# A change to a kernel

A Trainium2 kernel in raw Bass. Each change is traced through the code before it is run; then its result is given, and at the end why.

## The inputs

From the reference program:

~~~python
kernel_name = 'mk_conv_preact_d1_conv_nchw192_ee3bb5'
~~~

The reference program's inputs, by name, type and shape:

~~~text
x: float32 [8, 192, 128, 128]
L0_conv_Wi: float32 [64, 192]
L0_conv_bi: float32 [64]
L0_conv_W_ih: float32 [192, 64]
L0_conv_W_hh: float32 [192, 64]
L0_conv_b_ih: float32 [192]
L0_conv_b_hh: float32 [192]
L0_conv_Wo: float32 [192, 64]
L0_conv_bo: float32 [192]
~~~

## The kernel

This version passes the check below. Parts that the changes do not touch are left out, as marked.

~~~python
import concourse.bass as bass
from concourse import mybir
from contextlib import ExitStack
def gru_scan_2d_kernel(nc: bass.Bass, x, wi_t, bi, w_ih_t, w_hh_t, b_ih, b_hh, wo_t, bo,
                       avg_part, sel_low, sel_high_a, sel_high_b, out):
    fp32 = mybir.dt.float32
    ALU = mybir.AluOpType
    ACT = mybir.ActivationFunctionType
    B, C, HH, WW = x.shape
    D = wi_t.shape[1]
    P = 128
    EPS = 1e-5
    PX = HH * WW
    PAIRS = B // 2
    T = WW
    N2 = 2 * HH
    HALF = WW // 2
    TILE = 512
    ROWS = TILE // WW
    TILES = PX // TILE
    XW = 3 * TILE
    BW = 16
    NB = WW // BW
    CLOW = P
    CHIGH = C - CLOW
    SPART = C * PX // P
    CHUNK = 768
    CPI = SPART // CHUNK
    CHUNKS = 2 * CPI
    BNF = CHUNK // 2
    NSTAT = 2 * CPI
    N_WEIGHT_LOADS = 6 + 2 * (7 + 3 * 4)
    WSLOTS = 9
    SXS = 6
    XPS = 3
    XFS = 3
    HSLOTS = 10
    BLOCKS = TILES // 2
    TSLOTS = 16
    EDGE = 32
    assert 2 * CHUNKS == T and CHIGH == D == 64 and HH == WW == P
    x_px = x.rearrange("b c h w -> b c (h w)")
    out_px = out.rearrange("b c h w -> b c (h w)")
    x_flat = x.rearrange("b c h w -> b (c h w)").rearrange("b (p m) -> b p m", p=P)
    seq_next = nc.dram_tensor("seq_next", [P, NB, HH, BW], fp32).ap()
    ident_dram = nc.dram_tensor("ident_dram", [D, D], fp32).ap()
    hsum_last = [nc.dram_tensor(f"hsum_last{i}", [P, NB, HH, BW], fp32).ap() for i in range(2)]
    S_GROUPS, S_MEANS, S_CHANNELS, S_ROOT, S_BIAS = (64, 65), 66, 67, 68, 69
    EXTRA_STATS = (16, 28, 40, 52)
    stats_at = {}
    for t in range(2, CHUNKS):
        for place in range(3 if t in EXTRA_STATS else 2):
            stats_at[t, place] = (len(stats_at) // 2, len(stats_at) % 2)
    assert len(stats_at) == 2 * CHUNKS
    PROJECT_FROM = 71
    project_at = {PROJECT_FROM + 7 * m // 4: m for m in range(TILES)}
    project_ends = {t if t + 1 in project_at else t + 1: m for t, m in project_at.items()}
    project_tile = [j if k == 0 else TILES - 1 - j for j in reversed(range(TILES // 2)) for k in range(2)]
    UNITS = 3 * TILES
    finish_tile_of = [j if k == 0 else TILES - 1 - j for j in range(TILES // 2) for k in range(2)]
    FIRST_UNIT_AT = 6
    ACT_UNITS_UNTIL = 69
    unit_at = {t: t - FIRST_UNIT_AT for t in range(FIRST_UNIT_AT, ACT_UNITS_UNTIL)}
    N_ACT = len(unit_at)
    N_DVE = UNITS - N_ACT
    crowded = [t for t in project_at][2::3]
    for t in range(PROJECT_FROM, T):
        if len(unit_at) < UNITS and (t not in project_at or t in crowded):
            unit_at[t] = len(unit_at)
    assert len(unit_at) == UNITS and max(project_ends) < T and max(unit_at) + 2 < T and N_ACT % 3 == 0
    last_unit_at = {t: t - FIRST_UNIT_AT for t in range(FIRST_UNIT_AT, FIRST_UNIT_AT + UNITS)}
    def units_of(g):
        return last_unit_at if g + 1 == PAIRS else unit_at
    def act_units(g):
        return UNITS if g + 1 == PAIRS else N_ACT
    x_back_at, hsum_back_at, out_at = [], [], []
    for g in range(PAIRS):
        unit_step = {u: t for t, u in units_of(g).items()}
        x_back_at.append({unit_step[3 * n] - 4: n for n in range(TILES)})
        hsum_back_at.append({unit_step[6 * q] - 5: q for q in range(TILES // 2)})
        out_at.append({unit_step[3 * n + 2] + 1: n for n in range(TILES)})
    x_next_at = {t - 4: m for t, m in project_at.items()}
    seq_out_at = {t + 1: m // 2 for t, m in project_ends.items() if m % 2 == 1}
    SQUARES = (64, 32, 16, 0)
# ... lines 85 to 89 left out
    def square_pieces(k):
        p = SQUARES[k]
        q = SQUARES[k - 1] if k else HH
        pieces = [(slice(p // BW, q // BW), slice(p, HH))]
        if k:
            pieces.append((slice(q // BW, NB), slice(p, q)))
        return pieces
    BORDER = [(slice(1, NB), slice(8, 16)), (slice(0, 1), slice(16, HH)), (slice(0, 1), slice(0, 16)),
              (slice(1, NB), slice(0, 8))]
    BORDER_STEPS = [(120, 124), (T, 120), (T, T), (T, T)]
    FIRST_BORDER_AT = 125
    clear_at = {}
    for k, at in ((0, 101), (1, 117), (2, 124)):
# ... lines 103 to 107 left out
    CLEARS = len(clear_at) + len(BORDER)
# ... lines 109 to 112 left out
    DUOS = BLOCKS // 2
    duos = [[tuple(order[2 * n:2 * n + 2]) for n in range(DUOS)] for order in block_order]
    assert [second_home[j] for j in block_order[1][:7]] == list(range(WSLOTS, WSLOTS + 7))
    FIRST_CLEARS = [(DUOS, 7 * XW, NB * HH * BW), (DUOS + 1, 0, 2 * XW), (DUOS + 2, 2 * XW, 4 * XW),
                    (DUOS + 3, 4 * XW, 6 * XW), (DUOS + 4, 6 * XW, 7 * XW)]
    SX_FREE_AT = DUOS + 5
    ctx = ExitStack()
    with ctx:
        def sb(name, shape, dt=fp32):
            return ctx.enter_context(nc.sbuf_tensor(name, shape, dt))
        def sem(name):
            return ctx.enter_context(nc.semaphore(name))
# ... lines 125 to 162 left out
        same = [[first_rstd_w[:, (2 * k + m) * P:(2 * k + m + 1) * P] for m in range(2)] for k in range(2)]
# ... lines 164 to 172 left out
        at = (XPS + XFS) * XW
# ... lines 174 to 181 left out
        at = (XPS + XFS) * XW
        xe += [work[:, at + s * XW:at + (s + 1) * XW].rearrange("p (k n) -> p k n", k=3) for s in range(2)]
        xe += [seq[:, 0, EDGE:HH, :].rearrange("p r w -> p (r w)").rearrange("p (k n) -> p k n", k=3)]
        XE_XF = XPS + NB - 1
        XE_HS = XE_XF + XFS
# ... lines 187 to 198 left out
        bank = [ctx.enter_context(nc.psum_tensor(f"bank{i}", [P, TILE], fp32)) for i in range(8)]
# ... lines 200 to 208 left out
        w_loaded = sem("w_loaded")
        w_zeroed = sem("w_zeroed")
        w_ready = sem("w_ready")
        block_loaded = [sem(f"block_loaded{i}") for i in range(WSLOTS + HSLOTS)]
        block_counted = sem("block_counted")
        first_dve = sem("first_dve")
        first_pe = sem("first_pe")
        first_root = sem("first_root")
        same_made = sem("same_made")
        same_ready = sem("same_ready")
        duo_crossing = sem("duo_crossing")
        duo_projected = sem("duo_projected")
        seq_by_act = sem("seq_by_act")
        seq_by_dve = sem("seq_by_dve")
        sx_loaded = [sem(f"sx_loaded{i}") for i in range(SXS)]
        sx_used = sem("sx_used")
        xp_loaded = [sem(f"xp_loaded{i}") for i in range(XPS)]
        xp_used = sem("xp_used")
        high_ready = sem("high_ready")
        straight_ready = sem("straight_ready")
        staged = sem("staged")
        stage_stored = [sem(f"stage_stored{i}") for i in range(2)]
        seq_fetched = [sem(f"seq_fetched{i}") for i in range(3)]
        border_fetched = [sem(f"border_fetched{i}") for i in range(4)]
        hsum_dumped = [sem(f"hsum_dumped{i}") for i in range(3)]
        border_dumped = [sem(f"border_dumped{i}") for i in range(4)]
        hsum_cleared = sem("hsum_cleared")
        hs_loaded = [sem(f"hs_loaded{i}") for i in range(2)]
        xf_loaded = [sem(f"xf_loaded{i}") for i in range(XFS)]
        xf_stored = [sem(f"xf_stored{i}") for i in range(XFS)]
        unit_ready = sem("unit_ready")
        unit_begun = sem("unit_begun")
        ident_zeroed = sem("ident_zeroed")
        ident_written = sem("ident_written")
        ident_loaded = sem("ident_loaded")
        unit_added = sem("unit_added")
        unit_finished = sem("unit_finished")
# ... lines 246 to 267 left out
        NSD = 16
        NSP = 3
        NFD = 15
        NFP = 3
        ACT_PARTS = (4, 2)
        DVE_PARTS = (0, 2)
        def first_parts(per, n):
            return per[0] * min(n, DUOS) + per[1] * max(n - DUOS, 0)
        def state_before(g, t):
            return (T + 1) * g + t + 1
        def units_by_act(g, u):
            return N_ACT * (g - 1) + min(u, act_units(g))
        def units_by_dve(g, u):
            return N_DVE * (g - 1) + max(u - act_units(g), 0)
# ... lines 282 to 294 left out
        def as_pair(buf, c):
            return buf.rearrange("p (s d) -> p s d", d=2) if c == 0 else buf.rearrange("p (d b w) -> p d b w", d=2, b=NB)
        def rows_of(i):
            first = ROWS * i
            if first < HALF:
                return slice(2 * first, 2 * (first + ROWS) - 1, 2)
            top = 2 * (T - 1 - first) + 1
            low = top - 2 * ROWS
            return slice(top, low if low >= 0 else None, -2)
        def rows_among_eight(i):
            return slice(0, 2 * ROWS - 1, 2) if ROWS * i < HALF else slice(2 * ROWS - 1, None, -2)
        def eight_rows(q):
            return slice(2 * ROWS * q, 2 * ROWS * (q + 1))
        def columns(rows, side):
            v = rows.rearrange("p b r (w s) -> p r b w s", s=2)
            return v[:, :, :, :, 0] if side == 0 else v[:, :, ::-1, ::-1, 1]
        def natural(ps, side):
            return ps.rearrange("p (r s b w) -> p r s b w", r=ROWS, s=2, b=NB)[:, :, side]
        def blocked(ps, side):
            return ps.rearrange("p (b r w s) -> p r b w s", b=NB, r=ROWS, s=2)[:, :, :, :, side]
        def half(tile, side):
            rows = tile.rearrange("p (r w) -> p r w", r=ROWS)
            rows = rows[:, :, 0:HALF] if side == 0 else rows[:, :, WW - 1:HALF - 1:-1]
            return rows.rearrange("p r (b w) -> p r b w", b=NB)
        LOW = slice(0, D)
        HIGH = slice(D, P)
        HALVES = (LOW, HIGH)
        def image_lanes(g, a, n):
            return (LOW, HIGH)[a], (LOW, HIGH)[1 - a if 3 * n < act_units(g) else a]
        def unit_bias(u):
            return bo_high[:, 0:1] if u % 3 == 2 else bo_unit[:, u % 3:u % 3 + 1]
        def first_out(k, a, lower):
            lanes = HALVES[lower if a == 0 else 1 - lower]
            ps = first_ps[2 * (k % 3) + a][lanes, :]
            return lanes, ps.rearrange("p (b r w) -> p b r w", b=NB, r=ROWS)
        def first_rows(image, n, a, lower):
            return rows_of(duos[image][n][a] + (TILES // 2) * lower)
        block = ctx.enter_context(nc.Block())
        @block.sync
        def _(sp):
            def load_x(tile, pair, i, loaded):
                px = slice(i * TILE, (i + 1) * TILE)
                images = slice(2 * pair, 2 * pair + 2)
                sp.dma_start(tile[:, 0:2, :], x_px[images, 0:CLOW, px].rearrange("b c n -> c b n")).then_inc(loaded, 16)
                for k in range(2):
                    sp.dma_start(tile[k * D:(k + 1) * D, 2, :], x_px[2 * pair + k, CLOW:C, px]).then_inc(loaded, 16)
            def load_chunk(pair, n):
                k = CHUNKS * (pair - 1) + n
                if n >= SXS:
                    sp.wait_ge(sx_used, k - SXS + 1)
                elif pair == 1:
                    sp.wait_ge(duo_projected, SX_FREE_AT)
                else:
                    sp.wait_ge(xp_used, TILES * (pair - 1))
                src = x_flat[2 * pair + n % 2, :, n // 2 * CHUNK:(n // 2 + 1) * CHUNK]
                sp.dma_start(sx[:, k % SXS, :], src).then_inc(sx_loaded[k % SXS], 16)
            def load_next_x(pair, m):
                k = TILES * (pair - 1) + m
                if m < XPS:
                    sp.wait_ge(sx_used, CHUNKS * pair)
                else:
                    sp.wait_ge(xp_used, k - XPS + 1)
                load_x(xp[:, k % XPS], pair, project_tile[m], xp_loaded[k % XPS])
            def store_seq(pair, q):
                k = TILES // 2 * (pair - 1) + q
                sp.wait_ge(staged, 2 * (k + 1))
                rows = eight_rows(TILES // 2 - 1 - q)
                sp.dma_start(seq_next[:, :, rows, :], stage[:, k % 2]).then_inc(stage_stored[k % 2], 16)
            def fetch_seq(g, k):
                for c in range(2):
                    sp.wait_ge(x_z_ready[c], T * g + grown_at[k] + 1)
                stored = TILES // 2 * g + TILES // 2 - SQUARES[k] // (2 * ROWS)
                for a in range(2):
                    sp.wait_ge(stage_stored[a], 16 * ((stored + 1 - a) // 2))
                for blocks, rows in square_pieces(k):
                    sp.dma_start(seq[:, blocks, rows, :], seq_next[:, blocks, rows, :]).then_inc(seq_fetched[k], 16)
            def dump_hsum(g, k):
                for c in range(2):
                    sp.wait_ge(h_added[c], T * g + grown_at[k] + 1)
                for blocks, rows in square_pieces(k):
                    sp.dma_start(hsum_last[g % 2][:, blocks, rows, :], hsum[:, blocks, rows, :])\
                      .then_inc(hsum_dumped[k], 16)
            def fetch_border(g, i):
                for c in range(2):
                    sp.wait_ge(x_z_ready[c], T * g + BORDER_STEPS[i][c])
                stored = TILES // 2 * (g + 1) - (i == 0)
                for a in range(2):
                    sp.wait_ge(stage_stored[a], 16 * ((stored + 1 - a) // 2))
                blocks, rows = BORDER[i]
                sp.dma_start(seq[:, blocks, rows, :], seq_next[:, blocks, rows, :]).then_inc(border_fetched[i], 16)
            def dump_border(g, i):
                for c in range(2):
                    sp.wait_ge(h_added[c], T * g + BORDER_STEPS[i][c])
                blocks, rows = BORDER[i]
                sp.dma_start(hsum_last[g % 2][:, blocks, rows, :], hsum[:, blocks, rows, :])\
                  .then_inc(border_dumped[i], 16)
            def load_hsum(g, q):
                k = TILES // 2 * (g - 1) + q
                if q == 0:
                    for a in range(3):
                        sp.wait_ge(hsum_dumped[a], 16 * len(square_pieces(a)) * g)
                    for i in range(4):
                        sp.wait_ge(border_dumped[i], 16 * g)
                if k >= 2:
                    sp.wait_ge(unit_ready, 6 * (k - 1))
                sp.dma_start(hs[:, k % 2], hsum_last[(g - 1) % 2][:, :, eight_rows(q), :]).then_inc(hs_loaded[k % 2], 16)
            def load_x_again(g, n):
                k = TILES * (g - 1) + n
                if k >= XFS:
                    sp.wait_ge(xf_stored[k % XFS], 32 * (k // XFS))
                i = finish_tile_of[n]
                px = slice(i * TILE, (i + 1) * TILE)
                for a in range(2):
                    src = x_px[2 * (g - 1) + a, :, px].rearrange("(k c) n -> c k n", k=3)
                    sp.dma_start(xf[image_lanes(g, a, n)[1], k % XFS], src).then_inc(xf_loaded[k % XFS], 16)
            def store_out(g, n):
                k = TILES * (g - 1) + n
                s = k % XFS
                sp.wait_ge(unit_added, units_by_act(g, 3 * (n + 1)))
                if units_by_dve(g, 3 * (n + 1)):
                    sp.wait_ge(unit_finished, units_by_dve(g, 3 * (n + 1)))
                i = finish_tile_of[n]
                px = slice(i * TILE, (i + 1) * TILE)
                for a in range(2):
                    dst = out_px[2 * (g - 1) + a, :, px].rearrange("(k c) n -> c k n", k=3)
                    sp.dma_start(dst, xf[image_lanes(g, a, n)[0], s]).then_inc(xf_stored[s], 16)
            def load_last(i):
# ... lines 422 to 424 left out
                elif s < XPS:
                    sp.wait_ge(xp_used, TILES * (PAIRS - 1))
                elif s < XE_XF:
                    for c in range(2):
# ... lines 429 to 495 left out
        def _(pool):
# ... lines 497 to 502 left out
            def inverse_root(g):
                pool.wait_ge(half_ready, 1)
                pool.wait_ge(stat_dve, NSD * (g - 1) + 6)
                pool.tensor_tensor(sm[:, 5, :], sm[:, 0, :], minus_half[:, :], ALU.pow).then_inc(stat_root, 1)
            def clear(blocks, rows):
                pool.memset(hsum[:, blocks, rows, :], 0.0).then_inc(hsum_cleared, 1)
            def clear_border(g, i):
                pool.wait_ge(border_dumped[i], 16 * g)
                clear(*BORDER[i])
            def make_v(g, t, c):
                pool.wait_ge(z_ready[c], T * g + t + 1)
                pool.tensor_tensor(v[:, c, :], z[:, c, :], h[:, c, (t + 1) % 2, :], ALU.mult).then_inc(v_ready[c], 1)
            def add_h(g, t, c):
                pool.wait_ge(h_ready[c], state_before(g, t + 1))
                if T * g + t + c > 0:
                    pool.wait_ge(h_added[1 - c], T * g + t + c)
                px = pair_of(hsum, c, t)
                pool.tensor_tensor(px, px, as_pair(h[:, c, t % 2, :], c), ALU.add).then_inc(h_added[c], 1)
# ... lines 521 to 527 left out
            for g in range(PAIRS):
# ... lines 529 to 535 left out
                if g > 0:
                    for i in (0, 2, 3):
                        clear_border(g, i)
                pool.wait_ge(hsum_cleared, len(FIRST_CLEARS) + CLEARS * g)
                add_h(g, 0, 0)
                make_v(g, 2, 1)
# ... lines 542 to 550 left out
                for t in range(4, T):
# ... lines 552 to 557 left out
                    if g + 1 < PAIRS and t in clear_at:
                        k, blocks, rows = clear_at[t]
                        pool.wait_ge(hsum_dumped[k], 16 * len(square_pieces(k)) * (g + 1))
                        clear(blocks, rows)
        @block.scalar
        def _(act):
            act.wait_ge(w_zeroed, 1)
            def load(dst, src):
                act.dma_start(dst, src).then_inc(w_loaded, 16)
# ... lines 567 to 600 left out
            def project_first():
                for image in range(2):
                    act.wait_ge(first_dve, NFD * (image + 1))
                    for n in range(DUOS):
                        act.wait_ge(duo_projected, DUOS * image + n + 1)
                        for a in range(2 if image == 0 else 1):
                            for lower in range(2):
                                lanes, ps = first_out(DUOS * image + n, a, lower)
                                act.activation(seq[HALVES[1 - image], :, first_rows(image, n, a, lower), :], ps,
                                               ACT.Identity, bias=bseq_first[lanes, image:image + 1])\
                                   .then_inc(seq_by_act, 1)
            def project_next(pair, m):
                k = TILES * (pair - 1) + m
                s = k // 2 % 2
                act.wait_ge(xp_used, k + 1)
                if m % 2 == 0 and k >= 4:
                    act.wait_ge(stage_stored[s], 16 * (k // 4))
# ... lines 618 to 630 left out
            def add_bias(g, u):
                k = TILES * (g - 1) + u // 3
                act.wait_ge(unit_ready, UNITS * (g - 1) + u + 1)
                act.activation(xf[:, k % XFS, u % 3, :], unit_ps[:, :], ACT.Identity, bias=unit_bias(u))\
                   .then_inc(unit_added, 1)
            def gate_r(g, t, c):
                act.wait_ge(pre_r[c], T * g + t + 1)
                act.activation(r[:, c, :], rx_ps[c][:, 0:N2], ACT.Sigmoid, bias=brz[:, 0:1]).then_inc(r_ready[c], 1)
            def gate_z(g, t, c):
                act.wait_ge(pre_z[c], T * g + t + 1)
                act.activation(z[:, c, :], z_ps[c][:, 0:N2], ACT.Sigmoid, bias=brz[:, 1:2]).then_inc(z_ready[c], 1)
            def gate_n(g, t, c):
                act.wait_ge(t2_ready[c], T * g + t + 1)
                act.activation(hn_ps[c][:, 0:N2], r[:, c, :], ACT.Tanh, bias=bih[:, 2:3]).then_inc(n_ready[c], 1)
            def scan(g):
                for t in range(T):
                    gate_r(g, t, 0)
                    gate_z(g, t, 0)
                    gate_r(g, t, 1)
                    gate_n(g, t, 0)
                    gate_z(g, t, 1)
                    gate_n(g, t, 1)
                    if g > 0 and t in units_of(g) and units_of(g)[t] < act_units(g):
                        add_bias(g, units_of(g)[t])
                    if g + 1 < PAIRS and t in project_ends:
                        project_next(g + 1, project_ends[t])
            def store_last(i):
                s = i % TSLOTS
                act.wait_ge(x_finished, i + 1)
                px = slice(i * TILE, (i + 1) * TILE)
                images = slice(2 * (PAIRS - 1), 2 * PAIRS)
                act.dma_start(out_px[images, 0:CLOW, px].rearrange("b c n -> c b n"), xe[s][:, 0:2, :])\
                   .then_inc(xe_stored[s], 16)
                for k in range(2):
                    act.dma_start(out_px[2 * (PAIRS - 1) + k, CLOW:C, px], xe[s][k * D:(k + 1) * D, 2, :])\
                       .then_inc(xe_stored[s], 16)
# ... lines 667 to 675 left out
        def _(pe):
            pe.wait_ge(w_loaded, 16 * N_WEIGHT_LOADS)
            def group_means(g):
                pe.wait_ge(stat_dve, NSD * (g - 1) + 2)
                pe.matmul(stat_ps[:, 0:2], s_avg[:, :], mv[:, :, 0], start=True, stop=True).then_inc(stat_pe, 1)
            def channel_stats(g):
                pe.wait_ge(stat_dve, NSD * (g - 1) + 5)
                pe.matmul(stat_ps[:, 8:10], s_low[:, :], mv[:, 0, :], start=True, stop=True)
                pe.matmul(stat_ps[:, 10:12], s_low[:, :], mv[:, 1, :], start=True, stop=True)
                pe.matmul(stat_ps[:, 12:14], s_ha[:, :], mv[:, 0, :], start=True, stop=False)
                pe.matmul(stat_ps[:, 12:14], s_hb[:, :], mv[:, 1, :], start=False, stop=True).then_inc(stat_pe, 1)
            def mean_bias(g):
                pe.wait_ge(stat_dve, NSD * (g - 1) + 12)
                pe.matmul(stat_ps[:, 16:17], wi_high[:, :], sm[:, 8, 2:3], start=True, stop=False,
                          skip_group_check=True)
                pe.matmul(stat_ps[HIGH, 16:17], wi_low[:, :], sm[:, 8, 0:1], start=False, stop=True,
                          skip_group_check=True)
                pe.matmul(stat_ps[LOW, 16:17], wi_low[:, :], sm[:, 8, 1:2], start=False, stop=True,
                          skip_group_check=True).then_inc(stat_pe, 1)
            def make_same():
                pe.wait_ge(w_ready, 5)
                sel = (s_low[:, :], sel_both)
                for k in range(2):
                    for m in range(2):
                        at_col = (2 * k + m) * P
                        last = pe.matmul(same_ps[:, at_col:at_col + P], sel[k], sel[m], start=True, stop=True,
                                         skip_group_check=True)
                last.then_inc(same_made, 1)
            def first_group_means(image, of, to):
                pe.wait_ge(same_ready, 2)
                pe.wait_ge(first_dve, NFD * image + (2 if of == 0 else 5))
                for m in range(2):
                    for k in range(2):
                        last = pe.matmul(stat_ps[:, to + m:to + m + 1], same[k][m], mv[:, k, of:of + 1], start=k == 0,
                                         stop=k == 1, skip_group_check=True)
                last.then_inc(first_pe, 1)
            def first_mean_bias(image):
                pe.wait_ge(first_dve, NFD * image + 12)
                for k in range(2):
                    to = stat_ps[HALVES[k], 16:17]
                    pe.matmul(to, wi_low[:, :], sm[:, 8, 0:1], start=True, stop=False, skip_group_check=True)
                for k in range(2):
                    to = stat_ps[HALVES[k], 16:17]
                    last = pe.matmul(to, wi_high[HALVES[k], HALVES[1 - k]], sm[HALVES[k], 8, 1:2], start=False,
                                     stop=True, skip_group_check=True)
                last.then_inc(first_pe, 1)
            def first_phase(image, n, phase):
                k = DUOS * image + n
                tile = [home[block_home[image][j]] for j in duos[image][n]]
                if phase == 0 and k >= 3:
                    pe.wait_ge(seq_by_act, first_parts(ACT_PARTS, k - 2))
                    if first_parts(DVE_PARTS, k - 2):
                        pe.wait_ge(seq_by_dve, first_parts(DVE_PARTS, k - 2))
                if phase == 2:
                    pe.wait_ge(duo_crossing, k + 1)
                for side in range(2):
                    for a in range(2):
                        for lower in range(2):
                            out_lanes = HALVES[lower if a == 0 else 1 - lower]
                            if phase == 1:
                                lanes = HALVES[lower]
                                weights, px = w_high[image][lanes, HALVES[1 - lower]], tile[a][lanes, 2, :]
                            else:
                                lanes = HALVES[lower if phase == 0 else 1 - lower]
                                weights, px = w_low[image][lanes, :], tile[a][lanes, lower, :]
                            ps = first_ps[2 * (k % 3) + a][out_lanes, :]
                            last = pe.matmul(blocked(ps, side), weights, half(px, side),
                                             start=phase == 0 and side == 0, stop=phase == 2, skip_group_check=True)
                if phase == 1:
                    last.then_inc(duo_crossing, 1)
                if phase == 2:
                    last.then_inc(duo_projected, 1)
            def project_first(image):
                pe.wait_ge(first_dve, NFD * image + 14)
                first_phase(image, 0, 0)
                first_phase(image, 0, 1)
                for n in range(DUOS):
                    if n + 1 < DUOS:
                        first_phase(image, n + 1, 0)
                    first_phase(image, n, 2)
                    if n + 1 < DUOS:
                        first_phase(image, n + 1, 1)
            def project_high(pair, m, side):
                k = TILES * (pair - 1) + m
                tile = xp[:, k % XPS, 2, :]
                if side == 0:
                    pe.wait_ge(stat_dve, NSD * pair)
                    pe.wait_ge(xp_loaded[k % XPS], 48 * (k // XPS + 1))
                    if k > 0:
                        pe.wait_ge(staged, k)
                pe.matmul(blocked(next_ps[HIGH], side), wc[LOW, HIGH], half(tile[LOW], side), start=side == 0,
                          stop=False, skip_group_check=True)
                last = pe.matmul(blocked(next_ps[LOW], side), wc[HIGH, LOW], half(tile[HIGH], side), start=side == 0,
                                 stop=False, skip_group_check=True)
                if side == 1:
                    last.then_inc(high_ready, 1)
            def project_straight(pair, m, side):
                k = TILES * (pair - 1) + m
                if side == 0:
                    pe.wait_ge(high_ready, k + 1)
                pe.matmul(blocked(next_ps[HIGH], side), wa[HIGH, :], half(xp[HIGH, k % XPS, 0, :], side), start=False,
                          stop=False, skip_group_check=True)
                last = pe.matmul(blocked(next_ps[LOW], side), wb[LOW, :], half(xp[LOW, k % XPS, 1, :], side),
                                 start=False, stop=False, skip_group_check=True)
                if side == 1:
                    last.then_inc(straight_ready, 1)
            def project_crossed(pair, m, side):
                k = TILES * (pair - 1) + m
                if side == 0:
                    pe.wait_ge(straight_ready, k + 1)
                pe.matmul(blocked(next_ps[HIGH], side), wa[LOW, :], half(xp[LOW, k % XPS, 0, :], side), start=False,
                          stop=True, skip_group_check=True)
                last = pe.matmul(blocked(next_ps[LOW], side), wb[HIGH, :], half(xp[HIGH, k % XPS, 1, :], side),
                                 start=False, stop=True, skip_group_check=True)
                if side == 1:
                    last.then_inc(xp_used, 1)
            def unit_begins(g, u):
                k = TILES // 2 * (g - 1) + u // 6
                pe.wait_ge(hs_loaded[k % 2], 16 * (k // 2 + 1))
                if units_by_act(g, u):
                    pe.wait_ge(unit_added, units_by_act(g, u))
                if units_by_dve(g, u):
                    pe.wait_ge(unit_finished, units_by_dve(g, u))
            def sums(g, u, side):
                k = TILES // 2 * (g - 1) + u // 6
                return columns(hs[:, k % 2, :, rows_among_eight(finish_tile_of[u // 3]), :], side)
            def unit_x_half(g, u, side):
                if side == 0:
                    unit_begins(g, u)
                px = unit_x(g, u, side)
                pe.matmul(natural(unit_ps[HIGH], side), ident[LOW, :], px[LOW], start=side == 0, stop=False,
                          skip_group_check=True)
                last = pe.matmul(natural(unit_ps[LOW], side), ident[HIGH, :], px[HIGH], start=side == 0,
                                 stop=False, skip_group_check=True)
                if side == 1:
                    last.then_inc(unit_begun, 1)
            def unit_half(g, u, side):
                first = u >= act_units(g)
                if side == 0:
                    if first:
                        unit_begins(g, u)
                    else:
                        pe.wait_ge(unit_begun, units_by_act(g, u) + 1)
                px = sums(g, u, side)
                weights = (wo_c, wo_c) if u % 3 == 2 else (wo_a, wo_b)
                pe.matmul(natural(unit_ps[LOW], side), weights[0][LOW, HIGH if u % 3 == 1 else LOW], px[LOW],
                          start=first and side == 0, stop=True, skip_group_check=True)
                last = pe.matmul(natural(unit_ps[HIGH], side), weights[1][HIGH, LOW if u % 3 == 0 else HIGH], px[HIGH],
                                 start=first and side == 0, stop=True, skip_group_check=True)
                if side == 1:
                    last.then_inc(unit_ready, 1)
            def unit_x(g, u, side):
                k = TILES * (g - 1) + u // 3
                pe.wait_ge(xf_loaded[k % XFS], 32 * (k // XFS + 1))
                return natural(xf[:, k % XFS, u % 3, :], side)
            def x_part(g, ps, gate, c, t, start):
                px = as_pair(seq_first[:, c, t, :], c) if g > 0 and t < 2 else pair_of(seq, c, t)
                pe.matmul(as_pair(ps[LOW, :], c), wx[HIGH, gate, :], px[HIGH], start=start, stop=False,
                          skip_group_check=True)
                return pe.matmul(as_pair(ps[HIGH, :], c), wx[LOW, gate, :], px[LOW], start=start, stop=False,
                                 skip_group_check=True)
            def x_z(g, t, c):
                if T * g + t > 0:
                    pe.wait_ge(z_ready[c], T * g + t)
                x_part(g, z_ps[c][:, 0:N2], 1, c, t, True).then_inc(x_z_ready[c], 1)
            def x_r(g, t, c):
                if T * g + t > 0:
                    pe.wait_ge(t2_ready[c], T * g + t)
                x_part(g, rx_ps[c][:, 0:N2], 0, c, t, True)
            def x_n(g, t, c):
                x_part(g, rx_ps[c][:, N2:2 * N2], 2, c, t, False).then_inc(x_rn_ready[c], 1)
            def h_part(ps, gate, t, c, start):
                state = h[:, c, (t + 1) % 2, :]
                pe.matmul(ps[LOW, 0:N2], wh[LOW, gate, :], state[LOW], start=start, stop=True, skip_group_check=True)
                return pe.matmul(ps[HIGH, 0:N2], wh[HIGH, gate, :], state[HIGH], start=start, stop=True,
                                 skip_group_check=True)
            def h_r(g, t, c):
                pe.wait_ge(h_ready[c], state_before(g, t))
                pe.wait_ge(x_rn_ready[c], T * g + t + 1)
                h_part(rx_ps[c], 0, t, c, False).then_inc(pre_r[c], 1)
            def h_n(g, t, c):
                h_part(hn_ps[c], 2, t, c, True).then_inc(pre_n[c], 1)
            def h_z(g, t, c):
                pe.wait_ge(x_z_ready[c], T * g + t + 1)
                h_part(z_ps[c], 1, t, c, False).then_inc(pre_z[c], 1)
            def scan(g):
                if g == 0:
                    pe.wait_ge(seq_by_act, first_parts(ACT_PARTS, 2 * DUOS))
                    pe.wait_ge(seq_by_dve, first_parts(DVE_PARTS, 2 * DUOS))
                    pe.wait_ge(ident_loaded, 32)
                else:
                    pe.wait_ge(staged, TILES * g)
                x_r(g, 0, 0)
                x_n(g, 0, 0)
                x_z(g, 0, 0)
                for t in range(T):
                    u = units_of(g)[t] if g > 0 and t in units_of(g) else None
                    m = project_at[t] if g + 1 < PAIRS and t in project_at else None
                    ends = project_ends[t] if g + 1 < PAIRS and t in project_ends and m is None else None
                    beside_state = u is not None and u < act_units(g)
                    beside_input = u is not None and m is None
                    h_r(g, t, 0)
                    x_r(g, t, 1)
                    h_n(g, t, 0)
                    x_n(g, t, 1)
                    h_z(g, t, 0)
                    x_z(g, t, 1)
                    h_r(g, t, 1)
                    if m is not None:
                        project_high(g + 1, m, 0)
                    if ends is not None:
                        project_crossed(g + 1, ends, 0)
                    if beside_state:
                        unit_x_half(g, u, 0)
                    h_n(g, t, 1)
                    if m is not None:
                        project_high(g + 1, m, 1)
                    if ends is not None:
                        project_crossed(g + 1, ends, 1)
                    if beside_state:
                        unit_x_half(g, u, 1)
                    if g > 0 and t + 1 in first_read:
                        k = first_read[t + 1]
                        pe.wait_ge(seq_fetched[k], 16 * len(square_pieces(k)) * g)
                    if g > 0 and t + 1 == 2:
                        pe.wait_ge(seq_fetched[2], 16 * len(square_pieces(2)) * g)
                        for i in range(4):
                            pe.wait_ge(border_fetched[i], 16 * g)
                    if t + 1 < T:
                        x_r(g, t + 1, 0)
                    h_z(g, t, 1)
                    if t + 1 < T:
                        x_n(g, t + 1, 0)
                    if m is not None:
                        project_straight(g + 1, m, 0)
                    if beside_input:
                        unit_half(g, u, 0)
                    if t + 1 < T:
                        x_z(g, t + 1, 0)
                    if m is not None:
                        project_straight(g + 1, m, 1)
                    if beside_input:
                        unit_half(g, u, 1)
                    if u is not None and not beside_input:
                        for side in range(2):
                            unit_half(g, u, side)
                    if m is not None and t in project_ends:
                        for side in range(2):
                            project_crossed(g + 1, m, side)
                    if g + 1 < PAIRS:
                        if t == S_MEANS:
                            group_means(g + 1)
                        if t == S_CHANNELS:
                            channel_stats(g + 1)
                        if t == S_BIAS:
                            mean_bias(g + 1)
            def finish_last():
                for c in range(2):
                    pe.wait_ge(h_added[c], T * PAIRS)
                for i in range(TILES):
                    s = i % 2
                    if i >= 2:
                        pe.wait_ge(x_finished, i - 1)
                    for side in range(2):
                        px = columns(hsum[:, :, rows_of(i), :], side)
                        for to in (LOW, HIGH):
                            pe.matmul(natural(fin_ps[s][0][to], side), wo_a[HALVES[0], to], px[HALVES[0]],
                                      start=side == 0, stop=True, skip_group_check=True)
                            pe.matmul(natural(fin_ps[s][1][to], side), wo_b[HALVES[1], to], px[HALVES[1]],
                                      start=side == 0, stop=True, skip_group_check=True)
                    for side in range(2):
                        px = columns(hsum[:, :, rows_of(i), :], side)
                        for lanes in (LOW, HIGH):
                            last = pe.matmul(natural(fin_ps[s][2][lanes], side), wo_c[lanes, lanes], px[lanes],
                                             start=side == 0, stop=True, skip_group_check=True)
                    last.then_inc(fin_ready, 1)
            make_same()
            for image in range(2):
# ... lines 954 to 961 left out
        def _(dve):
            def weights_prepared():
                dve.wait_ge(w_loaded, 16 * N_WEIGHT_LOADS)
                dve.tensor_tensor(brz[:, 0:2], bih[:, 0:2], bhh[:, 0:2], ALU.add).then_inc(w_ready, 1)
                dve.tensor_scalar(wo_a[:, :], wo_a[:, :], 0.25, None, ALU.mult).then_inc(w_ready, 1)
                dve.tensor_scalar(wo_b[:, :], wo_b[:, :], 0.25, None, ALU.mult).then_inc(w_ready, 1)
                dve.tensor_scalar(wo_c[:, :], wo_c[:, :], 0.25, None, ALU.mult).then_inc(w_ready, 1)
                dve.tensor_tensor(sel_both, s_ha[:, :], s_hb[:, :], ALU.add).then_inc(w_ready, 1)
                dve.wait_ge(same_made, 1)
                for k, share in ((0, 2.0 / 3.0), (1, 1.0 / 3.0)):
                    dve.tensor_scalar(first_rstd_w[:, 2 * k * P:2 * (k + 1) * P],
                                      same_ps[:, 2 * k * P:2 * (k + 1) * P], share, None, ALU.mult)\
                       .then_inc(same_ready, 1)
            def half_chunk_stats(pair, n, k):
                c = CHUNKS * (pair - 1) + n
                if k == 0:
                    dve.wait_ge(sx_loaded[c % SXS], 16 * (c // SXS + 1))
                to = 12 * (n // 2) + 6 * k
                ins = dve.bn_stats(bn[:, n % 2, to:to + 6], sx[:, c % SXS, k * BNF:(k + 1) * BNF])
                if k == 1:
                    ins.then_inc(sx_used, 1)
            def make_t1(g, t, c):
                k = T * g + t
                dve.wait_ge(r_ready[c], k + 1)
                dve.wait_ge(pre_n[c], k + 1)
                dve.scalar_tensor_tensor(out=r[:, c, :], in0=hn_ps[c][:, 0:N2], scalar=bhh[:, 2:3], in1=r[:, c, :],
                                         op0=ALU.add, op1=ALU.mult).then_inc(t1_ready[c], 1)
            def make_t2(g, t, c):
                dve.wait_ge(t1_ready[c], T * g + t + 1)
                dve.tensor_tensor(r[:, c, :], rx_ps[c][:, N2:2 * N2], r[:, c, :], ALU.add).then_inc(t2_ready[c], 1)
            def make_u(g, t, c):
                dve.wait_ge(n_ready[c], T * g + t + 1)
                dve.scalar_tensor_tensor(out=hn_ps[c][:, N2:2 * N2], in0=z[:, c, :], scalar=1.0, in1=hn_ps[c][:, 0:N2],
                                         op0=ALU.subtract, op1=ALU.mult).then_inc(u_ready[c], 1)
            def make_h(g, t, c):
                k = T * g + t
                dve.wait_ge(u_ready[c], k + 1)
                dve.wait_ge(v_ready[c], k + 1)
                if k >= 2:
                    dve.wait_ge(h_added[c], k - 1)
                dve.tensor_tensor(h[:, c, t % 2, :], v[:, c, :], hn_ps[c][:, N2:2 * N2], ALU.subtract)\
                   .then_inc(h_ready[c], 1)
# ... lines 1004 to 1047 left out
            def stat_done(g, k):
                dve.wait_ge(stat_dve, NSD * (g - 1) + k)
            def stats_of_groups(g, a):
                dve.wait_ge(sx_used, CHUNKS * g)
                dve.bn_aggr(mv[:, a, :], bn[:, a, :]).then_inc(stat_dve, 1)
            def mean_gap(g):
                stat_done(g, 2)
                dve.wait_ge(stat_pe, NSP * (g - 1) + 1)
                dve.tensor_tensor(sm[:, 2, 0:2], mv[:, :, 0], stat_ps[:, 0:2], ALU.subtract).then_inc(stat_dve, 1)
            def mean_gap_squared(g):
                stat_done(g, 3)
                dve.tensor_tensor(sm[:, 3, 0:2], sm[:, 2, 0:2], sm[:, 2, 0:2], ALU.mult).then_inc(stat_dve, 1)
            def part_variance(g):
                stat_done(g, 4)
                dve.tensor_tensor(mv[:, :, 1], mv[:, :, 1], sm[:, 3, 0:2], ALU.add).then_inc(stat_dve, 1)
            def channel_variance(g):
                dve.wait_ge(stat_pe, NSP * (g - 1) + 2)
                chan = stat_ps[:, 8:14].rearrange("p (i k) -> p i k", k=2)
                dve.tensor_scalar(sm[:, 0, :], chan[:, :, 1], EPS, None, ALU.add).then_inc(stat_dve, 1)
                dve.tensor_copy(sm[:, 4, :], chan[:, :, 0]).then_inc(stat_dve, 1)
            def root_squared(g):
                dve.wait_ge(stat_root, g)
                dve.tensor_tensor(sm[:, 6, :], sm[:, 5, :], sm[:, 5, :], ALU.mult).then_inc(stat_dve, 1)
            def root_times_variance(g):
                stat_done(g, 8)
                dve.tensor_tensor(sm[:, 7, :], sm[:, 6, :], sm[:, 0, :], ALU.mult).then_inc(stat_dve, 1)
            def root_correction(g):
                stat_done(g, 9)
                dve.tensor_scalar(sm[:, 10, :], sm[:, 7, :], -0.5, 1.5, ALU.mult, ALU.add).then_inc(stat_dve, 1)
            def root_corrected(g):
                stat_done(g, 10)
                dve.tensor_tensor(sm[:, 11, :], sm[:, 5, :], sm[:, 10, :], ALU.mult).then_inc(stat_dve, 1)
            def mean_offset(g):
                stat_done(g, 11)
                dve.scalar_tensor_tensor(out=sm[:, 8, :], in0=sm[:, 4, :], scalar=-1.0, in1=sm[:, 11, :],
                                         op0=ALU.mult, op1=ALU.mult).then_inc(stat_dve, 1)
            def scaled_weight(g, i):
                stat_done(g, 11)
                w, plain = ((wa, wi_low), (wb, wi_low), (wc, wi_high))[i]
                dve.tensor_scalar(w[:, :], plain[:, :], sm[:, 11, i:i + 1], None, ALU.mult).then_inc(stat_dve, 1)
            def seq_bias(g):
                dve.wait_ge(stat_pe, NSP * (g - 1) + 3)
                dve.tensor_tensor(bseq[:, :], stat_ps[:, 16:17], bi2[:, :], ALU.add).then_inc(stat_dve, 1)
# ... lines 1091 to 1111 left out
            def finish_last():
                for i in range(TILES):
                    s = i % TSLOTS
                    dve.wait_ge(fin_ready, i + 1)
                    dve.wait_ge(xe_loaded[s], 48 * (i // TSLOTS + 1))
                    for k in range(3):
                        ins = dve.scalar_tensor_tensor(
                            out=xe[s][:, k, :], in0=fin_ps[i % 2][k][:, :],
                            scalar=(bo_low if k < 2 else bo_high)[:, 0:1], in1=xe[s][:, k, :],
                            op0=ALU.add, op1=ALU.add)
                    ins.then_inc(x_finished, 1)
            def count_block(image, j):
                s = block_home[image][j]
                uses = 2 if image == 1 and s in first_home else 1
                dve.wait_ge(block_loaded[s], 48 * uses)
                for k in range(3):
                    to = 6 * (2 * j + k) if k < 2 else 6 * (TILES + j)
                    ins = dve.bn_stats(bn[:, image, to:to + 6], home[s][:, k, :])
                ins.then_inc(block_counted, 1)
            def first_done(image, k):
                dve.wait_ge(first_dve, NFD * image + k)
            def first_statistics(image):
# ... lines 1134 to 1144 left out
                dve.wait_ge(first_pe, NFP * image + 2)
                dve.tensor_scalar(sm[:, 0, 0:2], stat_ps[:, 2:4], EPS, None, ALU.add).then_inc(first_dve, 1)
                dve.tensor_copy(sm[:, 4, 0:2], stat_ps[:, 0:2]).then_inc(first_dve, 1)
                dve.wait_ge(first_root, image + 1)
# ... lines 1149 to 1158 left out
                dve.tensor_scalar(w_low[image][:, :], wi_low[:, :], sm[:, 11, 0:1], None, ALU.mult)\
                   .then_inc(first_dve, 1)
                dve.tensor_scalar(w_high[image], wi_high[:, :], sm[:, 11, 1:2], None, ALU.mult).then_inc(first_dve, 1)
                dve.wait_ge(first_pe, NFP * image + 3)
                dve.tensor_tensor(bseq_first[:, image:image + 1], stat_ps[:, 16:17], bi2[:, :], ALU.add)\
                   .then_inc(first_dve, 1)
            def project_first():
                first_done(1, NFD)
                for n in range(DUOS):
                    dve.wait_ge(duo_projected, DUOS + n + 1)
                    for lower in range(2):
                        lanes, ps = first_out(DUOS + n, 1, lower)
                        dve.tensor_scalar(seq[HALVES[0], :, first_rows(1, n, 1, lower), :], ps,
                                          bseq_first[lanes, 1:2], None, ALU.add).then_inc(seq_by_dve, 1)
            for j in range(4):
                count_block(0, j)
# ... lines 1175 to 1185 left out
def kernel(x, L0_conv_Wi, L0_conv_bi, L0_conv_W_ih, L0_conv_W_hh, L0_conv_b_ih, L0_conv_b_hh, L0_conv_Wo, L0_conv_bo):
# ... lines 1187 to 1214 left out
    args = [nc.dram_tensor(name, a.shape, mybir.dt.from_np(a.dtype), kind="ExternalInput").ap()
            for name, a in arrays.items()]
    out = nc.dram_tensor("out", arrays["x"].shape, mybir.dt.float32, kind="ExternalOutput").ap()
# ... lines 1218 to 1220 left out
~~~

## The check

Each version is built for the chip and then run in the instruction-level simulator with its race detector on. The run must end, and the outputs must be finite and agree with the reference within bounds. A version can fail by a data race, a semaphore race, a deadlock, NaN or inf, wrong values, a read of memory that it has not written, or a refusal by the build. The simulator fills memory that was never written with NaN and refuses most reads of bytes that still belong to an earlier tile.

## Change 1, to the kernel above

~~~diff
--- before.py
+++ after.py
@@ -55,6 +55,7 @@
     PROJECT_FROM = 71
     project_at = {PROJECT_FROM + 7 * m // 4: m for m in range(TILES)}
     project_ends = {t if t + 1 in project_at else t + 1: m for t, m in project_at.items()}
+    whole_at = {t: m for t, m in project_at.items() if project_ends.get(t) == m}
     project_tile = [j if k == 0 else TILES - 1 - j for j in reversed(range(TILES // 2)) for k in range(2)]
     UNITS = 3 * TILES
     finish_tile_of = [j if k == 0 else TILES - 1 - j for j in range(TILES // 2) for k in range(2)]
@@ -224,7 +225,7 @@
         sx_used = sem("sx_used")
         xp_loaded = [sem(f"xp_loaded{i}") for i in range(XPS)]
         xp_used = sem("xp_used")
-        high_ready = sem("high_ready")
+        before_straight = sem("before_straight")
         straight_ready = sem("straight_ready")
         staged = sem("staged")
         stage_stored = [sem(f"stage_stored{i}") for i in range(2)]
@@ -755,6 +756,8 @@
                     first_phase(image, n, 2)
                     if n + 1 < DUOS:
                         first_phase(image, n + 1, 1)
+            def straight_before(pair, m):
+                return 2 * (pair - 1) * (TILES - len(whole_at)) + 2 * (m - sum(of < m for of in whole_at.values()))
             def project_high(pair, m, side):
                 k = TILES * (pair - 1) + m
                 tile = xp[:, k % XPS, 2, :]
@@ -767,27 +770,32 @@
                           stop=False, skip_group_check=True)
                 last = pe.matmul(blocked(next_ps[LOW], side), wc[HIGH, LOW], half(tile[HIGH], side), start=side == 0,
                                  stop=False, skip_group_check=True)
-                if side == 1:
-                    last.then_inc(high_ready, 1)
+                if m not in whole_at.values():
+                    last.then_inc(before_straight, 1)
             def project_straight(pair, m, side):
                 k = TILES * (pair - 1) + m
-                if side == 0:
-                    pe.wait_ge(high_ready, k + 1)
+                whole = m in whole_at.values()
+                pe.wait_ge(before_straight, 2 * k + side + 1)
                 pe.matmul(blocked(next_ps[HIGH], side), wa[HIGH, :], half(xp[HIGH, k % XPS, 0, :], side), start=False,
-                          stop=False, skip_group_check=True)
+                          stop=whole, skip_group_check=True)
                 last = pe.matmul(blocked(next_ps[LOW], side), wb[LOW, :], half(xp[LOW, k % XPS, 1, :], side),
-                                 start=False, stop=False, skip_group_check=True)
-                if side == 1:
+                                 start=False, stop=whole, skip_group_check=True)
+                if not whole:
                     last.then_inc(straight_ready, 1)
+                elif side == 1:
+                    last.then_inc(xp_used, 1)
             def project_crossed(pair, m, side):
                 k = TILES * (pair - 1) + m
-                if side == 0:
-                    pe.wait_ge(straight_ready, k + 1)
+                whole = m in whole_at.values()
+                if not whole:
+                    pe.wait_ge(straight_ready, straight_before(pair, m) + side + 1)
                 pe.matmul(blocked(next_ps[HIGH], side), wa[LOW, :], half(xp[LOW, k % XPS, 0, :], side), start=False,
-                          stop=True, skip_group_check=True)
+                          stop=not whole, skip_group_check=True)
                 last = pe.matmul(blocked(next_ps[LOW], side), wb[HIGH, :], half(xp[HIGH, k % XPS, 1, :], side),
-                                 start=False, stop=True, skip_group_check=True)
-                if side == 1:
+                                 start=False, stop=not whole, skip_group_check=True)
+                if whole:
+                    last.then_inc(before_straight, 1)
+                elif side == 1:
                     last.then_inc(xp_used, 1)
             def unit_begins(g, u):
                 k = TILES // 2 * (g - 1) + u // 6
@@ -874,14 +882,21 @@
                     ends = project_ends[t] if g + 1 < PAIRS and t in project_ends and m is None else None
                     beside_state = u is not None and u < act_units(g)
                     beside_input = u is not None and m is None
+                    whole = m is not None and t in whole_at
+                    after_whole = g + 1 < PAIRS and t - 1 in whole_at
                     h_r(g, t, 0)
+                    if after_whole:
+                        x_z(g, t, 0)
                     x_r(g, t, 1)
                     h_n(g, t, 0)
                     x_n(g, t, 1)
                     h_z(g, t, 0)
-                    x_z(g, t, 1)
+                    if not after_whole:
+                        x_z(g, t, 1)
                     h_r(g, t, 1)
-                    if m is not None:
+                    if after_whole:
+                        x_z(g, t, 1)
+                    elif m is not None:
                         project_high(g + 1, m, 0)
                     if ends is not None:
                         project_crossed(g + 1, ends, 0)
@@ -889,7 +904,7 @@
                         unit_x_half(g, u, 0)
                     h_n(g, t, 1)
                     if m is not None:
-                        project_high(g + 1, m, 1)
+                        project_high(g + 1, m, 0 if after_whole else 1)
                     if ends is not None:
                         project_crossed(g + 1, ends, 1)
                     if beside_state:
@@ -901,27 +916,38 @@
                         pe.wait_ge(seq_fetched[2], 16 * len(square_pieces(2)) * g)
                         for i in range(4):
                             pe.wait_ge(border_fetched[i], 16 * g)
-                    if t + 1 < T:
+                    if whole:
+                        h_z(g, t, 1)
+                        project_crossed(g + 1, m, 0)
+                        project_crossed(g + 1, m, 1)
                         x_r(g, t + 1, 0)
-                    h_z(g, t, 1)
-                    if t + 1 < T:
-                        x_n(g, t + 1, 0)
+                    elif after_whole:
+                        h_z(g, t, 1)
+                        project_high(g + 1, m, 1)
+                        x_r(g, t + 1, 0)
+                    else:
+                        if t + 1 < T:
+                            x_r(g, t + 1, 0)
+                        h_z(g, t, 1)
+                        if t + 1 < T:
+                            x_n(g, t + 1, 0)
                     if m is not None:
                         project_straight(g + 1, m, 0)
                     if beside_input:
                         unit_half(g, u, 0)
-                    if t + 1 < T:
+                    if whole or after_whole:
+                        x_n(g, t + 1, 0)
+                    elif t + 1 < T:
                         x_z(g, t + 1, 0)
                     if m is not None:
                         project_straight(g + 1, m, 1)
                     if beside_input:
                         unit_half(g, u, 1)
+                    if after_whole:
+                        x_z(g, t + 1, 0)
                     if u is not None and not beside_input:
                         for side in range(2):
                             unit_half(g, u, side)
-                    if m is not None and t in project_ends:
-                        for side in range(2):
-                            project_crossed(g + 1, m, side)
                     if g + 1 < PAIRS:
                         if t == S_MEANS:
                             group_means(g + 1)
~~~

### Trace

1. The hunks, in order.
 - `whole_at` keeps the entries of `project_at` whose `project_ends` step is the same step.
 - Semaphore `high_ready` becomes `before_straight`.
 - `straight_before` computes a base count for `straight_ready`.
 - `project_high` increments `before_straight` on both sides, for non-whole tiles only.
 - `project_straight` waits per side. For a whole tile it carries `stop` and, on side 1, `xp_used`.
 - `project_crossed` loses its wait for a whole tile and increments `before_straight` on both sides. Otherwise it waits per side on `straight_ready`.
 - `scan` moves `x_z`, `x_n`, `h_z`, `project_high` and `project_crossed` at steps `whole` and `after_whole`. Banks touched are `next_ps`, `z_ps`, `rx_ps`.

2. Which tiles are whole? `TILES` = 16384/512 = 32. The steps are 71+7m//4, which gives 71, 72, 74, 76, 78, 79, 81, 83, 85, ... and 125 for m=31. Only m = 0, 4, ..., 28 have t+1 in `project_at`, so `whole_at` = {71:0, 78:4, ..., 120:28}, eight tiles. The steps `after_whole` are 72, 79, ..., 121, and each has its own m (1, 5, ..., 29). No step is both kinds. In both kinds t+1 is at most 122, so the unguarded `x_r(g, t + 1, 0)` stays below T=128.

3. Counts of `before_straight`. A whole tile adds 2 in `project_crossed`, and a non-whole tile adds 2 in `project_high`. The wait is `2 * k + side + 1`. For m=0 of pair 1 it is 1, 2; for m=1 it is 3, 4; for m=31 it is 63, 64; pair 2 begins at 65. These match the order of issue, since a tile's straight parts are issued before the next tile's high parts. All increments come from PE matmuls, which the Trainium skill (TensorE) describes as completing in program order, so no other increment can meet a wait early.

4. Counts of `straight_ready`. There are 24 non-whole tiles, 48 increments per pair, and `2 * (pair - 1) * (TILES - len(whole_at))` is 48 per earlier pair. For m=1 one whole tile lies below, the base is 0, and the waits are 1, 2. For m=5 two lie below, the base is 6, and m=1, 2, 3 gave 6. For m=31 eight lie below, the base is 46, and the waits are 47, 48. All agree.

5. Counts of `xp_used`. Whole: once at straight side 1. Non-whole: once at crossed side 1. Tile m=0 finishes at step 71, m=1 at 73, and so on, still one per tile and in order of m. The waits `xp_used, k + 1` in `project_next` and `k - XPS + 1` in `load_next_x` keep their meaning. For a whole tile the last reader of `xp` is straight side 1, after crossed and high, so the reload finds every read done.

6. Does every tile still get all three parts? A whole tile gets high 0 and 1, crossed 0 and 1, then straight 0 and 1, all at step t. A non-whole tile ends at t+1, where `m is None`, so `ends` holds it. At an `after_whole` step the first `project_high` slot is taken by `x_z(g, t, 1)`, but high 0 follows `h_n` and high 1 follows `h_z`. None is lost or doubled.

7. Accumulation bits in `next_ps`. High side 0 has `start=True` and clears the bank over each quadrant it writes. High side 1 finds its columns clear and overwrites. Crossed and straight add. The order crossed before straight changes only the rounding. The wait for `staged` at high side 0 still keeps the clear behind the readers of the previous tile.

8. Whole crossed has no wait after high: is that a race? High writes `next_ps[HIGH]` from `wc[LOW, HIGH]` and `next_ps[LOW]` from `wc[HIGH, LOW]`. Crossed writes HIGH from `wa[LOW, :]` and LOW from `wb[HIGH, :]`. Each quadrant half is written from the same row tile in both parts. Between two TensorE writes, the Trainium skill (PSUM) names a collision only for different row tiles, so queue order is sufficient here.

9. Straight is the other row tile: `wa[HIGH, :]` to HIGH. Same-side elements are ordered by the wait. What of side 0 of straight against side 1 of the part before it? At step 71 the order is crossed 0, crossed 1, `x_r(72, 0)`, straight 0, with a wait of only 2k+1. That wait covers crossed 0, not crossed 1. The two touch disjoint columns (`s` = 1 and 0) of the same bank and quadrants, where the old code waited for both sides. The same holds for high 1 against straight 0 at steps 72 and 74.

10. Can those two overlap in time? Crossed 1 uses row/column tiles LOW→HIGH and HIGH→LOW. `x_r` then uses exactly the same two tiles, HIGH→LOW then LOW→HIGH, so each must stream behind crossed 1. Matmuls start and end in program order, and straight 0 is issued after both `x_r` matmuls. Thus crossed 1 has streamed out before straight 0 starts. At 72 `x_r(73, 0)` separates them too, and at 74 `x_r`, `h_z` and `x_n` do. No semaphore proves it, so a detector that wants one per bank for row tiles could object. The bytes themselves are disjoint.

11. Straight 1 against crossed 0 of the next step, non-whole: `h_r(g, t+1, 1)` lies before crossed 0 and waits `x_rn_ready[1]`, which `x_n(t+1, 1)` increments after straight 1. With in-order completion that orders straight 1.

12. Moved `x_z`. At step 71 `x_z(72, 0)` is not issued, and at 72 it comes after `h_r(72, 0)`, before `h_z(72, 0)`, which waits `x_z_ready[0]`. `x_z(72, 1)` comes after `h_r(72, 1)` and before `h_z(72, 1)`. At 72's end `x_z(73, 0)` is issued once. Every (t, c) has exactly one, in order. `x_z` still follows `x_r` and `x_n` of its own (t, c), so `fetch_seq` may still take `x_z_ready` as the last read of `seq`.

13. `x_n` moved behind straight 0: `x_r(t+1, 0)` with `start=True` precedes it, and `h_r(t+1, 0)` waits `x_rn_ready`. The t2 read of `rx_ps` is covered by the `t2_ready` wait in `x_r`. `h_z(t, 1)` ahead of `x_r` at a whole step waits for an `x_z(t, 1)` issued earlier in that step.

14. Is there a cycle? `project_high` at 72 waits `staged`, from ScalarE's `project_next` at the end of its step 71, which needs `xp_used` from straight 1 of PE step 71. ScalarE's gates of 71 need `pre_r`, `pre_z`, `pre_n` of 71, all issued before. `x_r(72, 0)` needs t2 of step 71, `c` = 0, also earlier. `x_z(72, 0)` needs z of step 71. No cycle forms. The rest of `project_next` is left out, and nothing printed there waits on the renamed semaphore.

15. Weighing: counts, coverage, accumulation bits and waits all close. The riskiest access is straight side 0 beside the still unawaited side 1 of the preceding part, in `next_ps`. It is closed by `x_r(g, t + 1, 0)` between them on the same tiles and by in-order matmuls, with disjoint columns. The forecast is a pass, with a bank-level race report as the main alternative.

Verdict before the run: it passes the check (chance of passing: 66 in 100).

### Result

The version failed with a data race.

~~~text
PsumBankConflict: PSUM bank conflict (core 0): PE WRITE(bank6) and the earlier PE WRITE(bank6) both use PSUM bank 6, partitions 64-95, and nothing orders them: the earlier instruction is PE instruction #2155 and engine PE is only synchronized with PE instructions through #2154. PSUM collision: two Tensor Engine matmuls from different row tiles (stationary operands at SBUF partitions 0 and 64, tiling mode 64x64) write the same PSUM bank quadrant (partitions 64-127 and 64-127) without ordering. The PE array runs different row tiles of one tiling mode concurrently; on trn2 this is NRT error 1004 (PSUM_COLLISION) at 4 or more fp32 columns per matmul and silently wrong sums at 1-2 columns.
Prior Instruction I-17482 :  PE Matmult out=[dt.float32@bank6_set+32769:[[512, 64], [16, 4], [64, 8], [2, 8]]] in=[dt.float32@work_set+127:[[13824, 64], [128, 4], [-1, 64]], dt.float32@wa_set:[[64, 64], [1, 64]]] start_tensor_calc=False stop_tensor_calc=False tile_size=(64, 64) tile_position=(0, 64) 
Current Instruction I-17488 :  PE Matmult wait:S[before_straight]>=1 out=[dt.float32@bank6_set+32768:[[512, 64], [16, 4], [64, 8], [2, 8]]] in=[dt.float32@work_set+884736:[[13824, 64], [128, 4], [1, 64]], dt.float32@wa_set+4096:[[64, 64], [1, 64]]] start_tensor_calc=False stop_tensor_calc=True tile_size=(64, 64) tile_position=(64, 64) 
~~~

## Trying a fix

Step 9 found the pair: I-17482, PE #2155, is crossed side 1 of tile 0; I-17488 is straight side 0, waiting `before_straight` at 1, which proves only through #2154. Step 10's streaming argument supplies no ordering. Both sides must be awaited; non-whole `project_crossed` has the same slip.

~~~diff
--- before.py
+++ after.py
@@ -776,5 +776,5 @@
                 k = TILES * (pair - 1) + m
                 whole = m in whole_at.values()
-                pe.wait_ge(before_straight, 2 * k + side + 1)
+                pe.wait_ge(before_straight, 2 * k + 2)
                 pe.matmul(blocked(next_ps[HIGH], side), wa[HIGH, :], half(xp[HIGH, k % XPS, 0, :], side), start=False,
                           stop=whole, skip_group_check=True)
@@ -789,5 +789,5 @@
                 whole = m in whole_at.values()
                 if not whole:
-                    pe.wait_ge(straight_ready, straight_before(pair, m) + side + 1)
+                    pe.wait_ge(straight_ready, straight_before(pair, m) + 2)
                 pe.matmul(blocked(next_ps[HIGH], side), wa[LOW, :], half(xp[LOW, k % XPS, 0, :], side), start=False,
                           stop=not whole, skip_group_check=True)
~~~

Each tile adds exactly two to `before_straight` before its straight part, and a non-whole tile two to `straight_ready` before its crossed part, so the new counts are reached by matmuls already issued and cannot deadlock. They cover both sides, so every change of row tile in `next_ps` is ordered. The remaining risk is a second fault in the moved `x_z` or `x_n`, or in a left-out line; the printed waits there close. Chance of passing: 86 in 100.

The patched version passed the check.

The pass confirms that awaiting both sides cures the fault: PE now waits for the whole preceding part. The patched version was not run on a chip. It gives up the split per side at these waits. "non-whole `project_crossed` has the same slip" is too strong: `h_r(g, t + 1, 1)` already waits for an `x_n` issued after straight side 1, so that hunk, not tested alone, adds no order that was missing.

## Why change 1 failed

The Trainium skill's PSUM page decides it: TensorE writes from different row tiles of one tiling mode to one bank and quadrant must be synchronized by software, disjoint columns included. Before the change, `high_ready` was incremented on side 1 alone and awaited at straight side 0, so the whole part before was done. The page gives error 1004 for such overlapping writes on trn2; whether this pair overlaps, with `x_r(g, t + 1, 0)` between, was not run.

The trace in hindsight. Step 10 went wrong. Step 9 had named the exact pair and the wait that misses it, and step 10 dismissed it: "Thus crossed 1 has streamed out before straight 0 starts."

That took program order and an intervening `x_r` on the same tiles for completion. In-order starts and ends do not keep a later matmul on another row tile from running while an earlier one still drains into PSUM. "The bytes themselves are disjoint" is no defence either, because the rule goes by bank and quadrant.

Step 15 repeated the error by calling the access closed. Step 9's remark that high side 1 against straight side 0 has the same gap was right, and the patched version closes that too. Step 11 had found a real wait between straight side 1 and the next step's crossed side 0; no such wait stood between the parts in steps 9 and 10. The counts in steps 2 to 5 hold.

To carry over. When a semaphore between TensorE matmuls of different row tiles of one tiling mode is split into per-side counts, check that every earlier write in that mode from another row tile to that bank and quadrant, disjoint columns included, is covered by this wait, or by another wait or an explicit drain that stands before. Intervening matmuls in program order do not replace the wait.
